# A change to a kernel

A Trainium2 kernel in raw Bass. Each change is traced through the code before it is run; then its result is given, and at the end why.

## The inputs

From the reference program:

~~~python
kernel_name = 'mk_hybrid_d1_jaxref_r8_083d00'
~~~

The reference program's inputs, by name, type and shape:

~~~text
L0_attn_a_x: float32 [32, 256, 128]
L0_attn_a_rel_pos: float32 [16, 256]
L0_attn_a_in_proj_w: float32 [384, 128]
L0_attn_a_in_proj_b: float32 [384]
L0_attn_a_out_w: float32 [128, 128]
L0_attn_a_out_b: float32 [128]
L0_attn_a_w1: float32 [512, 128]
L0_attn_a_b1: float32 [512]
L0_attn_a_w2: float32 [128, 512]
L0_attn_a_b2: float32 [128]
L0_attn_a_ln1_g: float32 [128]
L0_attn_a_ln1_b: float32 [128]
L0_attn_a_ln2_g: float32 [128]
L0_attn_a_ln2_b: float32 [128]
L0_attn_b_Wz: float32 [128, 128]
L0_attn_b_bz: float32 [128]
L0_attn_b_Wh: float32 [128, 128]
L0_attn_b_bh: float32 [128]
L0_attn_b_gamma: float32 [128]
L0_attn_b_beta: float32 [128]
L0_ffn_router_w: float32 [8, 128]
L0_ffn_gate_w: float32 [8, 128, 256]
L0_ffn_gate_b: float32 [8, 256]
L0_ffn_up_w: float32 [8, 128, 256]
L0_ffn_up_b: float32 [8, 256]
L0_ffn_down_w: float32 [8, 256, 128]
L0_ffn_down_b: float32 [8, 128]
~~~

## The kernel

This version passes the check below. Parts that the changes do not touch are left out, as marked.

~~~python
import concourse.bass as bass
from concourse import mybir
from contextlib import ExitStack, contextmanager
F32 = mybir.dt.float32
F32R = mybir.dt.float32r
BF16 = mybir.dt.bfloat16
F16 = mybir.dt.float16
I32 = mybir.dt.int32
U32 = mybir.dt.uint32
ALU = mybir.AluOpType
ACT = mybir.ActivationFunctionType
AXX = mybir.AxisListType.X
P = 128
EPS = 1e-5
MASKED = -1.0e30
class Chain:
# ... lines 17 to 20 left out
    def mark(self, instruction):
        self.n += 1
        instruction.then_inc(self.semaphore, 1)
        return self.base + self.n
    def wait(self, value):
        self.engine.wait_ge(self.semaphore, value)
    def step(self, instruction):
        self.wait(self.mark(instruction))
# ... lines 29 to 38 left out
    def sem(name):
        made.append(nc.alloc_semaphore(name=name))
        return made[-1]
# ... lines 42 to 48 left out
        self.H, self.ML = rel_pos.shape
# ... lines 50 to 62 left out
        self.SLOTS = -(-self.TURNS // self.BODY) * self.BODY
def build(nc, ins, out):
    s = Shapes(ins["L0_attn_a_x"], ins["L0_attn_a_rel_pos"], ins["L0_attn_a_w1"], ins["L0_ffn_gate_w"])
    assert s.E == P and s.QT == 2 and s.H == 16 and s.HD == 8 and s.NE == 8
    with ExitStack() as kept:
        xres = kept.enter_context(nc.sbuf_tensor("xres", [P, s.TILES, s.E], F32))
        ident = kept.enter_context(nc.sbuf_tensor("ident", [P, P], F32))
        identb = kept.enter_context(nc.sbuf_tensor("identb", [P, P], BF16))
# ... lines 71 to 78 left out
        region = Region(kept.enter_context(nc.sbuf_tensor("region", [P, s.REGION], F32)),
                        kept.enter_context(nc.sbuf_tensor("region_r", [P, s.REGION_R], F32R)))
# ... lines 81 to 90 left out
class Region:
    def __init__(self, words, words_r):
        self.words = {F32: words, F32R: words_r}
    def user(self):
        taken = {F32: 0, F32R: 0}
        def part(n, dt=F32):
            at = taken[dt]
# ... lines 98 to 101 left out
class Dispatch:
    def __init__(self, nc, ctx, s, tag, w, share):
        self.nc, self.s, self.w, self.share, self.last = nc, s, w, share, 0
        def sb(name, shape, dt=F32):
            return ctx.enter_context(nc.sbuf_tensor(tag + name, shape, dt))
# ... lines 107 to 122 left out
    def number(self, ch, m):
        ch.wait(self.last)
# ... lines 125 to 134 left out
    def members(self, ch):
        ch.wait(self.last)
        return self.nc.vector.tensor_tensor(self.member[:], self.hot[:, 0], self.hot[:, 1], ALU.add)
    def below(self, dif):
        first = self.sorted[:, :, 0:1].broadcast_to([P, self.s.TILES, 8])
# ... lines 140 to 155 left out
    def add_base(self, ch, ranks):
        ch.wait(self.last)
        self.then(ch, self.nc.vector.tensor_tensor(self.pos[:], ranks[:, 0:4 * self.s.NE].rearrange("p (t e) -> p t e", e=self.s.NE),
                                                   self.per_expert(self.base[:]), ALU.add))
        ch.wait(self.last)
# ... lines 161 to 166 left out
    def sum_places(self, ch):
        ch.wait(self.last)
# ... lines 169 to 176 left out
    def pick_places(self, ch, ring):
        ch.wait(self.last)
        return self.nc.vector.tensor_copy(self.index[:, ring], self.index_f[:])
def slot_tables(nc, ctx, s, tag, w):
    def sb(name, shape, dt=F32):
        return ctx.enter_context(nc.sbuf_tensor(tag + name, shape, dt))
    NE, ST, V = s.NE, s.SLOTS, nc.vector
# ... lines 184 to 190 left out
    def make(ch):
        tilesf = w["tilesf"][:]
        ch.mark(V.tensor_copy(w["pad_at"][:], w["base"][:]))
        ch.step(V.tensor_tensor(count[:], w["base"][:], w["caps"][:], ALU.subtract))
        ch.mark(V.memset(unit[:], 1.0))
# ... lines 196 to 198 left out
        ch.step(V.tensor_tensor_scan(ends[:], unit[:], tiles_f[:], 0.0, ALU.mult, ALU.add))
        ch.step(V.tensor_tensor(ge[:], per_slot(tilesf), across(ends[0:1, :]), ALU.is_ge))
        ch.step(V.reduce_sum(ex_f[:], ge[:], AXX))
        ch.step(V.tensor_tensor(ge[:], ge[:], across(tiles_f[0:1, :]), ALU.mult))
        ch.step(V.reduce_sum(st_f[:], ge[:], AXX))
        ch.step(V.tensor_tensor(st_f[:], tilesf, st_f[:], ALU.subtract))
        ch.step(V.scalar_tensor_tensor(st_f[:], ex_f[:], float(s.CAP // s.Q), st_f[:], ALU.mult, ALU.add))
        ch.step(V.tensor_scalar(st_f[:], st_f[:], float(s.Q), None, ALU.mult))
# ... lines 207 to 209 left out
        ch.step(V.tensor_tensor(fours, fours, w["bits"][:].rearrange("p (a u) -> p a u", a=1).broadcast_to([1, ST // 4, 4]), ALU.mult))
        ch.step(V.reduce_sum(ex_w[:], fours, AXX))
        ch.step(V.tensor_copy(ex_h[:], ex_w[:]))
        ch.step(V.scalar_tensor_tensor(ex_w[:, 0:ST // 4 - 1], ex_h[:, 1:ST // 4], float(NE ** 4), ex_h[:, 0:ST // 4 - 1],
                                       ALU.mult, ALU.add))
        return V.tensor_copy(w["expert"][:], ex_w[:])
    return make
def attention(nc, ctx, s, ins, xres, ident, identb, w, z, region, share, slots_dram, pads_dram):
    H, HD, FF, B = s.H, s.HD, s.FF, s.B
    LANE = 32
    PAIRS = H // 2
    SLOTS = LANE // HD
    VW = 32
# ... lines 223 to 229 stand in the diff
    def sem(name):
        return ctx.enter_context(nc.semaphore(name))
    wqkv = sb("wqkv", [P, 3 * s.E])
    bqk = sb("bqk", [P, 2])
# ... lines 234 to 243 left out
    bias32 = part(2 * len(ON_DVE) * BK).rearrange("p (h q) -> p h q", q=BK)
    biashi = sb("biashi", [P, max(1, 2 * len(ON_PE)), BK], F32R)
    biaslo = sb("biaslo", [P, max(1, 2 * len(ON_PE)), BK], F32R)
    identr = sb("identr", [P, P], F32R)
    biasb = part(H * P).bitcast(BF16).rearrange("p (h q) -> p h q", q=2 * P)
    neghalf = sb("neghalf", [P, 4])
    qs, ks = [[part(8 * P, F32R).rearrange("p (j q) -> p j q", q=2 * P) for n in range(RING)] for _ in range(2)]
    vaug = sb("vaug", [P, RING, 2, H, VW])
    zeros = sb("zeros", [2 * H, 2 * P])
# ... lines 253 to 256 left out
    def plain(j):
        return slice(2 * ON_DVE.index(j), 2 * ON_DVE.index(j) + 2)
    def parts(j):
        return slice(2 * ON_PE.index(j), 2 * ON_PE.index(j) + 2)
    x_dram = ins["L0_attn_a_x"].rearrange("b (t p) e -> p (b t) e", p=P)
    with ExitStack() as c2:
        def sb2(name, shape, dt=F32):
            return c2.enter_context(nc.sbuf_tensor(name, shape, dt))
        def sem2(name):
            return c2.enter_context(nc.semaphore(name))
# ... lines 267 to 276 left out
        relpad = sb2("relpad", [H, 3 * P])
        hank = sb2("hank", [P, H, 2 * P])
# ... lines 279 to 300 left out
        with nc.Block() as block:
# ... lines 302 to 379 left out
            def _(dve):
# ... lines 381 to 386 left out
                def take_bias(j):
# ... lines 388 to 391 left out
                    else:
                        ch.step(nc.vector.tensor_copy(biashi[:, parts(j), 0:2 * P], src))
                        nc.vector.tensor_tensor(biaslo[:, parts(j), 0:2 * P], src, biashi[:, parts(j), 0:2 * P].bitcast(F32),
                                                ALU.subtract).then_inc(bias_taken, 1)
# ... lines 396 to 418 left out
                nc.vector.tensor_scalar(bvrows[:], ones[:], bvcol[:], None, ALU.mult).then_inc(taken, 1)
# ... lines 420 to 424 left out
                ch.step(nc.vector.tensor_scalar(w1[:], w1[:], gcol[:, 2:3], None, ALU.mult))
                ch.step(nc.vector.tensor_copy(w1hi[:], w1[:]))
                nc.vector.tensor_tensor(w1lo[:], w1[:], w1hi[:].bitcast(F32), ALU.subtract)
# ... lines 428 to 435 left out
            def _(pe):
# ... lines 437 to 446 left out
                for c in range(4):
                    last = nc.tensor.transpose(pw[0][:, c * P:(c + 1) * P], wrow[:, c, :], ident[:])
                last.then_inc(full, 1)
                for c in range(4):
                    nc.tensor.transpose(pw[1][:, c * P:(c + 1) * P], wrow[:, 4 + c, :], ident[:])
                for c in range(4):
                    last = nc.tensor.transpose(pw[2][:, c * P:(c + 1) * P], w2row[:, c * P:(c + 1) * P], ident[:])
# ... lines 454 to 457 left out
                nc.tensor.transpose(pw[3][:, s.E:s.E + s.NE], rrow[:], ident[0:s.NE, 0:s.NE])
# ... lines 459 to 471 left out
                pe.wait_ge(filled, 2)
    xn = sb("xn", [P, 2, s.E])
    xnT = sb("xnT", [P, 2 * P])
# ... lines 475 to 481 stand in the diff
    rs = sb("rs", [P, RING, 2, 2])
    stats2 = sb("stats2", [P, 2, 6])
# ... lines 484 to 491 stand in the diff
    later = ExpertWeights(nc, ctx, s, ins, ident, w, region)
    tables = slot_tables(nc, ctx, s, "first_", w)
    outT = sb("outT", [P, 2, 512])
    rden = sb("rden", [P, 2 * H, 1])
# ... lines 496 to 506 left out
    max_banks = ctx.enter_context(nc.psum_tensor("max_banks", [P, 2, 512], F32))
    bankTW = ctx.enter_context(nc.psum_tensor("bankTW", [P, 2, 512], F32))
    bankO = ctx.enter_context(nc.psum_tensor("bankO", [P, 2, 512], F32))
    def bankT(lo=0, hi=512):
        return bankTW[:, 0, lo:hi]
    def bankW(lo=0, hi=512):
        return bankTW[:, 1, lo:hi]
    T_full, T_free, W_full, W_free = sem("T_full"), sem("T_free"), sem("W_full"), sem("W_free")
# ... lines 515 to 521 stand in the diff
    arg2_ready, rs2_ready = sem("arg2_ready"), sem("rs2_ready")
    xm_ready, ysum_ready = sem("xm_ready"), sem("ysum_ready")
    xm_high, arg3_ready, rs3_ready, d_normed = sem("xm_high"), sem("arg3_ready"), sem("rs3_ready"), sem("d_normed")
    d_compared, d_sorted, d_exped, d_chosen, d_placed, d_relabelled = (
# ... lines 526 to 532 left out
    def exists(c):
        return 0 <= c < B
    def uses_of(order, b):
        return [u for u, at in order.items() if exists(b - at) and (u != "rank" or (b - at) % 2 == 1)]
    def use(order, name, c):
        b = c + order[name]
        return sum(len(uses_of(order, e)) for e in range(FIRST, b)) + uses_of(order, b).index(name)
    def useT(name, c):
        return use(T_USES, name, c)
# ... lines 542 to 544 left out
    OFF_PE = tuple(j for j in range(PAIRS) if j not in ON_PE)
    def wait_exp(engine, c, j):
        if j in ON_PE:
# ... lines 548 to 552 left out
    def some(n):
        return n > 0
# ... lines 555 to 558 left out
    def rows(h):
        return slice(LANE * (h % 4), LANE * (h % 4 + 1))
# ... lines 561 to 566 left out
    with nc.Block() as block:
        @block.tensor
        def _(pe):
            def takeT(name, c):
                n = useT(name, c)
                if some(n):
                    pe.wait_ge(T_free, n)
            def takeW(name, c):
                n = useW(name, c)
                if some(n):
                    pe.wait_ge(W_free, n)
            def norm_T(c):
# ... lines 579 to 582 left out
                for t in range(2):
                    last = nc.tensor.transpose(bankW(t * P, (t + 1) * P), xn[:, t, :], ident[:])
                last.then_inc(W_full, 1)
            def project_q(c):
# ... lines 587 to 590 left out
                nc.tensor.matmul(bankT(0, 2 * P), wqkv[:, 0:s.E], xnT[:], start=True, stop=True).then_inc(T_full, 1)
# ... lines 592 to 598 left out
                                            start=True, stop=True)
                last.then_inc(W_full, 1)
            def max_T(c, n):
                if not exists(c):
# ... lines 603 to 610 stand in the diff
                if some(8 * c + j):
                    pe.wait_ge(maxed_free, 8 * c + j)
                for hh in range(2):
                    h = 2 * j + hh
                    nc.tensor.matmul(max_banks[:, hh, 0:P], biasb[:, h, P:2 * P], identb[:], start=True, stop=False,
                                     skip_group_check=True)
                    nc.tensor.matmul(max_banks[:, hh, P:2 * P], biasb[:, h, 0:P], identb[:], start=False, stop=False,
                                     skip_group_check=True)
                    nc.tensor.matmul(max_banks[:, hh, 2 * P:BK], biasb[:, h, 0:P], identb[:], start=False, stop=False,
                                     skip_group_check=True)
            def bias_of_scores(c, j):
                if not exists(c) or j not in ON_PE:
                    return
                pe.wait_ge(scores_free, 8 * c + j)
                for hh in range(2):
                    h = 2 * ON_PE.index(j) + hh
                    nc.tensor.matmul(score_banks[:, hh, 0:BK], identr[:], biashi[:, h, :], start=True, stop=False,
                                     skip_group_check=True)
                    nc.tensor.matmul(score_banks[:, hh, 0:BK], identr[:], biaslo[:, h, :], start=False, stop=False,
                                     skip_group_check=True)
            def for_max(n, j, second):
                for hh in range(2):
                    h = 2 * j + hh
                    if second:
                        last = nc.tensor.matmul(max_banks[:, hh, 2 * P:BK], qs[n][rows(h), h // 4, 0:P],
                                                ks[n][rows(h), h // 4, 0:P], start=False, stop=True, skip_group_check=True)
                    else:
                        last = nc.tensor.matmul(max_banks[:, hh, 0:2 * P], qs[n][rows(h), h // 4, P:2 * P],
                                                ks[n][rows(h), h // 4, :], start=False, stop=True, skip_group_check=True)
                return last
            def for_scores(n, j, second):
                on_pe = j in ON_PE
                for hh in range(2):
                    h = 2 * j + hh
                    if second:
                        last = nc.tensor.matmul(score_banks[:, hh, 2 * P:BK], ks[n][rows(h), h // 4, P:2 * P],
                                                qs[n][rows(h), h // 4, P:2 * P],
                                                start=not on_pe, stop=True, skip_group_check=on_pe)
                    else:
                        last = nc.tensor.matmul(score_banks[:, hh, 0:2 * P], ks[n][rows(h), h // 4, 0:P], qs[n][rows(h), h // 4, :],
                                                start=not on_pe, stop=True, skip_group_check=on_pe)
                return last
            def fill(c, n, j, c_max, n_max, j_max):
                assert (j - j_max) % 2 == 1
                bias_of_scores(c, j)
                bias_for_max(c_max, j_max)
# ... lines 657 to 663 stand in the diff
                    if exists(c_max):
                        last_max = for_max(n_max, j_max, second)
                    if exists(c):
                        last = for_scores(n, j, second)
                if exists(c_max):
                    last_max.then_inc(maxed_full, 1)
                if exists(c):
                    last.then_inc(scores_full, 1)
            def weigh(c, n, g):
                if not exists(c):
                    return
                if g == 0:
                    pe.wait_ge(W_free, useW("project", c) + 1)
                if g % 2 == 0 and some(2 * c - 1 + g // 2):
                    pe.wait_ge(O_taken, 2 * c - 1 + g // 2)
                wait_exp(pe, c, 2 * g + 1)
                lo = (g % 2) * 2 * P
                for kt in range(2):
                    for i in range(4):
                        h = 4 * g + i
                        out, cols = (lo, slice(0, 2 * P)) if kt == 0 else (lo + P, slice(2 * P, BK))
                        last = nc.tensor.matmul(bankO[VW * i:VW * (i + 1), g // 2, out:lo + 2 * P], vaug[:, n, kt, h, :],
                                                p32[:, (h // 2) % 4, h % 2, cols], start=(kt == 0), stop=(kt == 1),
                                                skip_group_check=True)
                last.then_inc(weighed, 1)
            def turn(c):
# ... lines 690 to 693 left out
                for g in range(QUADS):
                    lo = (g % 2) * 2 * P
                    last = nc.tensor.transpose(bankT(g * P, (g + 1) * P), outT[:, g // 2, lo:lo + P], ident[:])
                last.then_inc(T_full, 1)
                takeW("ot", c)
                for g in range(QUADS):
                    lo = (g % 2) * 2 * P + P
                    last = nc.tensor.transpose(bankW(g * P, (g + 1) * P), outT[:, g // 2, lo:lo + P], ident[:])
                last.then_inc(W_full, 1)
            def out_T(c):
# ... lines 704 to 707 left out
                for t in range(2):
                    last = nc.tensor.transpose(bankT(t * P, (t + 1) * P), onrm[:, t, :], ident[:])
                last.then_inc(T_full, 1)
            def out_proj(c):
                if not exists(c):
                    return
                pe.wait_ge(T_free, useT("oT", c) + 1)
# ... lines 715 to 719 left out
            def mlp_T(c):
# ... lines 721 to 726 left out
                last.then_inc(T_full, 1)
            def mlp_up_0(c):
                if not exists(c):
                    return
                pe.wait_ge(T_free, useT("xmT", c) + 1)
# ... lines 732 to 739 left out
            def mlp_up_1(c):
# ... lines 741 to 750 left out
                last.then_inc(T_full, 1)
            def mlp_down(c, t):
                if not exists(c):
                    return
                if t == 0:
                    pe.wait_ge(T_free, useT("up", c) + 1)
# ... lines 757 to 762 left out
            def row_T(c):
# ... lines 764 to 767 left out
                for t in range(2):
                    last = nc.tensor.transpose(bankT(t * P, (t + 1) * P), d.rows[:, c % DEPTH, t, 0:s.E], ident[:])
                last.then_inc(T_full, 1)
            def router(c):
                if not exists(c):
                    return
                pe.wait_ge(T_free, useT("row", c) + 1)
# ... lines 775 to 782 left out
                    return
                pe.wait_ge(d_chosen, m + 1)
                takeW("rank", c)
                d.rank(bankW(0, 5 * s.NE)).then_inc(W_full, 1)
# ... lines 787 to 797 stand in the diff
                mlp_up_1(b - 2)
                mlp_up_0(b - 2)
                fill(b, n, 4, b + 1, after, 7)
                row_T(b - 4)
                weigh(b, n, 0)
                router(b - 4)
# ... lines 804 to 814 stand in the diff
                mlp_down(b - 2, 0)
            for b in BODIES:
                body(b, b % RING)
            pe.wait_ge(scores_free, 8 * B)
            later.turn_biases(pe, score_banks[:, 0, :])
# ... lines 820 to 825 stand in the diff
                if some(c - RING + 1):
                    dve.wait_ge(xl_ready, c - RING + 1)
                    dve.wait_ge(xn_ready, c - RING + 1)
                for t in range(2):
                    ch.mark(nc.vector.bn_stats(stats[:, t, :], tile(c, t)))
                ch.wait(ch.base + ch.n)
            def norm_moments(c, n):
                if not exists(c):
                    return
                for t in range(2):
                    last = ch.mark(nc.vector.bn_aggr(mv[:, n, t, :], stats[:, t, :]))
                ch.wait(last)
                if some(c):
                    dve.wait_ge(rs1_ready, c)
                nc.vector.tensor_scalar(arg[:, 0, :], mv[:, n, :, 1], 1.0, EPS, ALU.mult, ALU.add)
                nc.vector.tensor_scalar(arg[:, 1, :], mv[:, n, :, 1], 1.0 + EPS, EPS * EPS, ALU.mult, ALU.add).then_inc(arg1_ready, 1)
            def take_q(c):
                if not exists(c):
                    return
                dve.wait_ge(hi_ready, 2 * c + 1)
                nc.vector.scalar_tensor_tensor(lo[:, 0, :], bankT(0, 2 * P), bqk[:, 0:1], hi[:, 0, :].bitcast(F32),
                                               ALU.add, ALU.subtract).then_inc(T_free, 1)
            def take_k(c):
                if not exists(c):
                    return
# ... lines 851 to 876 stand in the diff
                dve.wait_ge(scores_full, 8 * c + j + 1)
                i = ON_DVE.index(j)
                if i >= 2:
                    wait_exp(dve, c, ON_DVE[i - 2])
                elif some(c):
                    wait_exp(dve, c - 1, ON_DVE[i - 2])
                nc.vector.tensor_tensor(ebuf[:, half_of_ebuf(c, j), :, :], score_banks[:, :, 0:BK], bias32[:, plain(j), :],
                                        ALU.add).then_inc(scores_free, 1)
            def normalise(c):
                if not exists(c):
                    return
                dve.wait_ge(T_full, useT("ot", c) + 1)
                dve.wait_ge(W_full, useW("ot", c) + 1)
                turned = bankTW[:].rearrange("p t (h c) -> p (t h) c", c=VW)
                ch.step(nc.vector.reciprocal(rden[:], turned[:, :, HD:HD + 1]))
                for t, free in ((0, T_free), (1, W_free)):
                    nc.vector.tensor_tensor(onrm[:, t, :].rearrange("p (h d) -> p h d", d=HD), turned[:, t * H:(t + 1) * H, 0:HD],
                                            rden[:, t * H:(t + 1) * H, :].broadcast_to([P, H, HD]), ALU.mult).then_inc(free, 1)
            def second_norm(c, n):
# ... lines 896 to 899 left out
                if some(c):
# ... lines 901 to 905 left out
                for t in range(2):
                    last = ch.mark(nc.vector.bn_stats(stats2[:, t, :], y1[:, t, :]))
                ch.wait(last)
            def second_moments(c):
                if not exists(c):
                    return
                for t in range(2):
                    last = ch.mark(nc.vector.bn_aggr(mv2[:, t, :], stats2[:, t, :]))
                ch.wait(last)
                if some(c):
                    dve.wait_ge(rs2_ready, c)
                nc.vector.tensor_scalar(arg2[:], mv2[:, :, 1], 1.0, EPS, ALU.mult, ALU.add).then_inc(arg2_ready, 1)
# ... lines 918 to 924 left out
            def take_low_xm(c):
# ... lines 926 to 928 left out
                nc.vector.tensor_tensor(xmlo[:], bankT(0, 2 * P), xmhi[:].bitcast(F32), ALU.subtract).then_inc(T_free, 1)
            def row_stats(c):
                if not exists(c):
                    return
                dve.wait_ge(W_free, useW("down", c) + 1)
                if some(c):
                    dve.wait_ge(d_normed, c)
                for t in range(2):
                    ch.mark(nc.vector.bn_stats(stats3[:, t, :], tile(c, t)))
            def row_moments(c):
                if not exists(c):
                    return
                ch.wait(ch.base + ch.n)
                for t in range(2):
                    last = ch.mark(nc.vector.bn_aggr(mv3[:, t, :], stats3[:, t, :]))
                ch.wait(last)
                nc.vector.tensor_scalar(arg3[:], mv3[:, :, 1], 1.0, EPS, ALU.mult, ALU.add).then_inc(arg3_ready, 1)
# ... lines 946 to 964 left out
            def place_a(c):
                if group(c) is None:
                    return
                dve.wait_ge(W_full, useW("rank", c) + 1)
                d.add_base(ch, bankW(0, 5 * s.NE))
                d.move_base(bankW(0, 5 * s.NE)).then_inc(W_free, 1)
# ... lines 971 to 976 left out
            def place_d(c):
# ... lines 978 to 982 left out
                        dve.wait_ge(scattered[k][m % 2], 64 * (m // 2))
                dve.wait_ge(d_normed, 2 * m + 2)
                d.label(2 * m % DEPTH, m)
# ... lines 986 to 1027 stand in the diff
            tables(ch).then_inc(tabled, 1)
            wait_exp(dve, B - 1, PAIRS - 1)
            d.below(exps).then_inc(d_sorted, 1)
            later.take_biases(dve, score_banks[:, 0, :])
# ... lines 1032 to 1035 left out
            ch.step(nc.vector.tensor_scalar(z["z_cols"][:, 2:3], z["z_cols"][:, 0:1], -1.0, None, ALU.mult))
            ch.wait(ch.base + ch.n)
        @block.scalar
        def _(act):
            def take_norm(c):
# ... lines 1041 to 1043 left out
                nc.scalar.copy(xnT[:], bankW(0, 2 * P)).then_inc(W_free, 1)
            def take_upper_q(c):
                if not exists(c):
                    return
                if some(c):
                    act.wait_ge(spread, 16 * COPIES * c)
                act.wait_ge(T_full, useT("project", c) + 1)
                nc.scalar.activation(hi[:, 0, :], bankT(0, 2 * P), ACT.Identity, bias=bqk[:, 0:1]).then_inc(hi_ready, 1)
            def take_values(c):
# ... lines 1053 to 1055 left out
                if some(c - RING + 1):
                    act.wait_ge(weighed, 4 * (c - RING + 1))
                nc.scalar.copy(vaug[:, c % RING, :, :, 0:HD], bankW(2 * P, 4 * P).rearrange("p (t h d) -> p t h d", t=2, d=HD))
            def take_upper_k(c):
# ... lines 1060 to 1072 stand in the diff
                if j % 2 == 0 and some(4 * c + j // 2 - 1):
                    act.wait_ge(weighed, 4 * c + j // 2 - 1)
                if j in ON_PE:
                    act.wait_ge(scores_full, 8 * c + j + 1)
                    nc.scalar.activation(p32[:, j % 4, :, :], score_banks[:, :, 0:BK], ACT.Exp).then_inc(scores_free, 1)
                else:
                    act.wait_ge(scores_free, 8 * c + j + 1)
                    nc.scalar.activation(p32[:, j % 4, :, :], ebuf[:, half_of_ebuf(c, j), :, :], ACT.Exp).then_inc(exped, 1)
            def take_O(c, half):
                if not exists(c):
                    return
                if half == 0 and some(c):
                    act.wait_ge(W_full, useW("ot", c - 1) + 1)
                act.wait_ge(weighed, 4 * c + 2 * half + 2)
                nc.scalar.copy(outT[:, half, :], bankO[:, half, :]).then_inc(O_taken, 1)
            def take_xmT(c):
                if not exists(c):
                    return
                act.wait_ge(T_full, useT("xmT", c) + 1)
                if some(c):
                    act.wait_ge(W_full, useW("up", c - 1) + 1)
                    act.wait_ge(T_full, useT("up", c - 1) + 1)
                nc.scalar.copy(xmhi[:], bankT(0, 2 * P)).then_inc(xm_high, 1)
# ... lines 1096 to 1103 left out
            def take_up_1(c):
                if not exists(c):
                    return
                act.wait_ge(T_full, useT("up", c) + 1)
# ... lines 1108 to 1110 left out
                last.then_inc(T_free, 1)
            def take_oT(c):
                if not exists(c):
                    return
                act.wait_ge(T_full, useT("oT", c) + 1)
                nc.scalar.copy(oT[:], bankT(0, 2 * P)).then_inc(T_free, 1)
            def take_rowT(c):
                if not exists(c):
                    return
                act.wait_ge(T_full, useT("row", c) + 1)
                if some(c):
                    act.wait_ge(W_full, useW("router", c - 1) + 1)
                nc.scalar.copy(dT[:], bankT(0, 2 * P)).then_inc(T_free, 1)
            def take_logits(c):
                if not exists(c):
                    return
                act.wait_ge(W_full, useW("router", c) + 1)
                if c % 2 == 0 and c >= 2:
                    act.wait_ge(d_compared, c // 2)
# ... lines 1130 to 1156 stand in the diff
                    act.wait_ge(pads_made, 2)
                    act.dma_start(slots_dram[s.NE * s.CAP:s.NE * (s.CAP + s.Q), :].rearrange("(n p) c -> p n c", p=P),
                                  pad_rows_sb).then_inc(pads_left, 16)
            act.wait_ge(d_sorted, 1)
            nc.scalar.activation(exps, exps, ACT.Exp).then_inc(d_exped, 1)
        @block.sync
        def _(sp):
            def spread_slot(n, src, c, slot):
                dst = (qs, ks)[c][n]
                sp.dma_start(dst[slot:P:SLOTS, :, :].bitcast(F32), src[:, c, :].bitcast(F32)).then_inc(spread, 16)
            def spread_projected(c, n):
                if not exists(c):
                    return
                if some(c - RING + 1):
                    sp.wait_ge(scores_full, 8 * (c - RING + 1))
                for part in range(2):
                    sp.wait_ge(hi_ready, 2 * c + 1 + part)
                    for slot in UPPER[part]:
                        spread_slot(n, hi, part, slot)
                sp.dma_start(qs[n][SLOTS - 1:P:LANE // 2, :, :].bitcast(F32), zeros[:]).then_inc(spread, 16)
                sp.wait_ge(T_free, useT("project", c) + 1)
                spread_slot(n, lo, 0, LOWER[0])
                sp.wait_ge(W_free, useW("project", c) + 1)
                spread_slot(n, lo, 1, LOWER[1])
# ... lines 1181 to 1190 stand in the diff
                spread_max(b + 1, after)
            for b in BODIES:
                body(b, b % RING)
            sp.wait_ge(weighed, 4 * B)
# ... lines 1195 to 1211 left out
        def _(pool):
            ch = Chain(pool, gchain)
            def roots(c, n):
# ... lines 1215 to 1217 left out
                if some(c - RING + 1):
                    pool.wait_ge(xn_ready, c - RING + 1)
                    pool.wait_ge(xl_ready, c - RING + 1)
                nc.gpsimd.tensor_tensor(rs[:, n].rearrange("p a t -> p (a t)"), arg[:].rearrange("p a t -> p (a t)"),
                                        neghalf[:], ALU.pow).then_inc(rs1_ready, 1)
            def norm_apply(c, n):
# ... lines 1224 to 1226 left out
                if some(c):
                    pool.wait_ge(W_full, useW("norm", c - 1) + 1)
                for t in range(2):
                    last = nc.gpsimd.tensor_scalar(xn[:, t, :], tile(c, t), mv[:, n, t, 0:1], rs[:, n, 1, t:t + 1],
                                                   ALU.subtract, ALU.mult)
                last.then_inc(xn_ready, 1)
            def normed_input(c, n):
                if not exists(c):
                    return
                if some(c - RING + 1):
                    pool.wait_ge(W_free, useW("att", c - RING) + 1)
                for t in range(2):
                    last = nc.gpsimd.tensor_scalar(xlb[:, n, t, :], tile(c, t), mv[:, n, t, 0:1], rs[:, n, 0, t:t + 1],
                                                   ALU.subtract, ALU.mult)
# ... lines 1241 to 1253 left out
            def second_apply(c):
# ... lines 1255 to 1257 left out
                if some(c):
                    pool.wait_ge(T_full, useT("xmT", c - 1) + 1)
# ... lines 1260 to 1263 left out
            def biased_input(c):
# ... lines 1265 to 1270 left out
                ch.wait(last)
# ... lines 1272 to 1317 left out
            def body(b, n):
                after, before = (n + 1) % RING, (n - 1) % RING
# ... lines 1320 to 1343 left out
class ExpertWeights:
    def __init__(self, nc, ctx, s, ins, ident, w, region):
        self.nc, self.s, self.ins, self.ident, self.w = nc, s, ins, ident, w
        NE, EF, E = s.NE, s.EF, s.E
# ... lines 1348 to 1355 left out
        self.loaded, self.small, self.turned = (
            ctx.enter_context(nc.semaphore(n)) for n in ("experts_loaded", "biases_loaded", "biases_turned"))
# ... lines 1358 to 1376 left out
    def split(self, dve, ch):
# ... lines 1378 to 1382 left out
        ch.wait(last)
def pad_rows(engine, s, w, slots_dram, pads_dram, experts, padded):
    for e in experts:
        first = engine.value_load(w["pad_at"][0:1, e:e + 1], min_val=0, max_val=s.NE * s.CAP - s.Q)
        engine.dma_start(slots_dram[bass.ds(first, s.Q), :], pads_dram[e * s.Q:(e + 1) * s.Q, :]).then_inc(padded, 16)
def run_dispatched(nc, s, tag, ident, w, slots_dram, choice_dram):
    NE, EF, E, ST = s.NE, s.EF, s.E, s.TURNS
# ... lines 1390 to 1393 left out
    with phase(nc) as (ctx, new_sem):
        def sb(name, shape, dt=F32):
            return ctx.enter_context(nc.sbuf_tensor(tag + name, shape, dt))
        def sem(name):
            return new_sem(tag + name)
        def pb(name, n):
            return [ctx.enter_context(nc.psum_tensor(f"{tag}{name}{i}", [P, 512], F32)) for i in range(n)]
# ... lines 1401 to 1417 left out
        with nc.Block() as block:
# ... lines 1419 to 1428 left out
            def _(pe):
# ... lines 1430 to 1436 left out
                def gate_up(i):
# ... lines 1438 to 1441 left out
                    for f in range(NF):
                        if i >= 2:
                            pe.wait_ge(hid_done, i * NF + (f + 1 - 2 * NF))
                        for k in range(2):
                            at = slice(k * EF + f * P, k * EF + (f + 1) * P)
# ... lines 1447 to 1474 left out
            def _(act):
                def high(i):
# ... lines 1477 to 1479 left out
                    nc.scalar.copy(xhi[:, i % 2, :], bx[i % 2][:, 0:2 * P]).then_inc(hi_done, 1)
                def upper_weights(i, e):
                    if i >= 2:
                        act.wait_ge(gu_full, i * NF - 2)
                    nc.scalar.copy(whi[:, i % 2, :], w["hi"][:, bass.ds(e, 1), :].rearrange("p a f -> p (a f)")).then_inc(wh_ready, 1)
# ... lines 1485 to 1502 left out
            def _(dve):
                def low(i, e):
# ... lines 1505 to 1512 left out
                    nc.vector.tensor_tensor(xlo[:, i % 2, :], bx[i % 2][:, 0:2 * P], xhi[:, i % 2, :].bitcast(F32),
                                            ALU.subtract).then_inc(lo_done, 1)
# ... lines 1515 to 1541 left out
            def _(sp):
                for i in range(ST):
# ... lines 1544 to 1546 left out
                    first = sp.value_load(w["table"][0:1, i:i + 1], min_val=0, max_val=s.NE * s.CAP + (s.NE - 1) * s.Q)
# ... lines 1548 to 1552 left out
def combine(nc, s, xres, share, choice_dram, out):
    E, TILES, N = s.E, s.TILES, s.N
# ... lines 1555 to 1594 left out
def recurrence(nc, s, ins, xres, ident, w, consts, shares, slots_dram, pads_dram, choice_dram):
    E, B, S, NE = s.E, s.B, s.S, s.NE
    share = shares[0]
    DEPTH = s.DEPTH
    with phase(nc) as (ctx, sem):
        def sb(name, shape, dt=F32):
            return ctx.enter_context(nc.sbuf_tensor(name, shape, dt))
# ... lines 1602 to 1622 left out
        halves = sem("z_halves")
# ... lines 1624 to 1664 left out
        with nc.Block() as block:
            @block.vector
            def _(dve):
# ... lines 1668 to 1677 left out
                def statistics(i, q):
# ... lines 1679 to 1692 left out
                    ch.wait(ch.base + ch.n)
# ... lines 1694 to 1696 left out
                    ch.wait(last)
                    nc.vector.tensor_scalar(arg[:, q, :], mv[:, q, :, 1], 1.0, EPS, ALU.mult, ALU.add).then_inc(ready, 1)
# ... lines 1699 to 1707 left out
                def scan(b, q, valued):
                    ch.wait(valued)
                    nc.vector.tensor_tensor_scan(hs[:, q, :], keep[:, q, :], val[:], 0.0, ALU.mult, ALU.add).then_inc(scanned, 1)
# ... lines 1711 to 1730 left out
                nc.vector.memset(half[:], -0.5).then_inc(halves, 1)
                nc.vector.scalar_tensor_tensor(centre[:], ident[:], -1.0 / E, gamma[:, 0, :], ALU.add, ALU.mult).then_inc(centred, 1)
# ... lines 1733 to 1761 left out
            def _(pool):
                ch = Chain(pool, gchain)
                pool.wait_ge(halves, 1)
# ... lines 1765 to 1786 left out
            def _(pe):
# ... lines 1788 to 1820 left out
                def router(b, ranked):
# ... lines 1822 to 1826 left out
                    for t in range(2):
                        at = (2 * (b % 2) + t) * NE
# ... lines 1829 to 1849 left out
            def _(act):
                def normalise(b, q):
# ... lines 1852 to 1854 left out
                    for t in range(2):
                        last = nc.scalar.activation(xl[:, b % 3, t, :], tile(b, t), ACT.Identity, bias=shift[:, q, t:t + 1],
                                                    scale=rs[:, q, t:t + 1])
                    last.then_inc(normed, 1)
                def take_x(b, q):
# ... lines 1860 to 1862 left out
                    nc.scalar.copy(xT[:, q, :], bx[q][:, 0:2 * P]).then_inc(x_taken, 1)
# ... lines 1864 to 1871 left out
                def take_logits(b):
# ... lines 1873 to 1875 left out
                    at = 2 * (b % 2)
                    nc.scalar.copy(d.logits[:, at:at + 2, :].rearrange("p t e -> p (t e)"), br[:, at * NE:(at + 2) * NE]
                                   ).then_inc(d_logits_taken, 1)
                def norm_outputs(b, q, i):
# ... lines 1880 to 1883 left out
                    for t in range(2):
                        last = nc.scalar.activation(zn[:, q, t, :], bx[q][:, (2 + t) * P:(3 + t) * P], ACT.Identity,
                                                    scale=rs[:, i % 2, 2 + t:3 + t])
# ... lines 1887 to 1898 left out
                def take(b):
# ... lines 1900 to 1902 left out
                    nc.scalar.copy(dT[:], bd[:, 0:2 * P]).then_inc(d_x_taken, 1)
# ... lines 1904 to 1960 left out
~~~

## The check

Each version is built for the chip and then run in the instruction-level simulator with its race detector on. The run must end, and the outputs must be finite and agree with the reference within bounds. A version can fail by a data race, a semaphore race, a deadlock, NaN or inf, wrong values, a read of memory that it has not written, or a refusal by the build. The simulator fills memory that was never written with NaN and refuses most reads of bytes that still belong to an earlier tile.

## Change 1, to the kernel above

~~~diff
--- before.py
+++ after.py
@@ -223,7 +223,7 @@
     RING = 3
     QUADS = H // 4
     BK = 3 * P
-    ON_PE = (3, 6)
+    ON_PE = ()
     ON_DVE = tuple(j for j in range(PAIRS) if j not in ON_PE)
     def sb(name, shape, dt=F32):
         return ctx.enter_context(nc.sbuf_tensor(name, shape, dt))
@@ -475,7 +475,6 @@
     xlb = sb("xlb", [P, RING, 2, s.E])
     hi, lo = (part(4 * P, F32R).rearrange("p (c q) -> p c q", c=2) for _ in range(2))
     maxhi = sb("maxhi", [H, 2 * P], F32R)
-    maxlo = sb("maxlo", [H, 2 * P], F32R)
     stats = sb("stats", [P, 2, 6])
     mv = sb("mv", [P, RING, 2, 2])
     arg = sb("arg", [P, 2, 2])
@@ -484,8 +483,10 @@
     mv2 = sb("mv2", [P, 2, 2])
     arg2 = sb("arg2", [P, 2])
     rs2 = sb("rs2", [P, 2])
-    mx = sb("mx", [P, RING, H, 3])
-    mq = sb("mq", [P, H])
+    mx = sb("mx", [P, 2, H], BF16)
+    copied = sb("copied", [P, H, BK], BF16)
+    fold = sb("fold", [P, H, 2, P // 2], BF16)
+    FOLDS = ((0, 3), (3, 6), (6, 8))
     ebuf = sb("ebuf", [P, 2, 2, BK])
     exps = ebuf[:].rearrange("p n h q -> p (n h q)")[:, 0:8 * s.TILES].rearrange("p (t e) -> p t e", e=8)
     p32 = part(8 * BK).rearrange("p (n h q) -> p n h q", n=4, h=2)
@@ -515,7 +516,7 @@
     scores_full, scores_free = sem("scores_full"), sem("scores_free")
     maxed_full, maxed_free = sem("maxed_full"), sem("maxed_free")
     spread, max_spread = sem("spread"), sem("max_spread")
-    hi_ready, lo_ready, maxhi_ready, max_ready = sem("hi_ready"), sem("lo_ready"), sem("maxhi_ready"), sem("max_ready")
+    hi_ready, lo_ready, folded, max_ready = sem("hi_ready"), sem("lo_ready"), sem("folded"), sem("max_ready")
     exped, weighed, O_taken = sem("exp_done"), sem("pv_done"), sem("O_taken")
     arg1_ready, rs1_ready, xn_ready, xlb_ready, xl_ready = (sem("arg1_ready"), sem("rs1_ready"), sem("xn_ready"),
                                                             sem("xlb_ready"), sem("xl_ready"))
@@ -603,8 +604,8 @@
                     return
                 pe.wait_ge(max_ready, c + 1)
                 takeT("max", c)
-                nc.tensor.transpose(bankTW[0:H, 0, 0:P], mx[:, n, :, 2], ident[:])
-                nc.tensor.transpose(bankTW[0:H, 0, P:2 * P], mq[:], ident[:]).then_inc(T_full, 1)
+                nc.tensor.matmul(bankTW[0:H, 0, 0:P], mx[:, 1, :], identb[:], start=True, stop=True)
+                nc.tensor.matmul(bankTW[0:H, 0, P:2 * P], mx[:, 0, :], identb[:], start=True, stop=True).then_inc(T_full, 1)
             def bias_for_max(c, j):
                 if not exists(c):
                     return
@@ -657,7 +658,7 @@
                 if exists(c_max) and j_max == 0:
                     pe.wait_ge(spread, 16 * COPIES * (c_max + 1))
                 if exists(c) and j == 0:
-                    pe.wait_ge(max_spread, 32 * (c + 1))
+                    pe.wait_ge(max_spread, 16 * (c + 1))
                 if exists(c) and some(8 * c + j):
                     pe.wait_ge(scores_free, 8 * c + j)
                 for second in (False, True):
@@ -787,11 +788,11 @@
             def body(b, n):
                 after, before = (n + 1) % RING, (n - 1) % RING
                 fill(b, n, 0, b + 1, after, 3)
+                weigh(b - 1, before, 3)
                 mlp_down(b - 3, 1)
+                fill(b, n, 1, b + 1, after, 4)
                 mlp_T(b - 2)
-                fill(b, n, 1, b + 1, after, 4)
                 project_kv(b + 2)
-                weigh(b - 1, before, 3)
                 fill(b, n, 2, b + 1, after, 5)
                 turn(b - 1)
                 fill(b, n, 3, b + 1, after, 6)
@@ -804,11 +805,11 @@
                 fill(b, n, 5, b + 2, before, 0)
                 out_T(b - 1)
                 norm_T(b + 3)
-                max_T(b + 1, after)
+                weigh(b, n, 1)
                 rank(b - 5)
                 fill(b, n, 6, b + 2, before, 1)
                 out_proj(b - 1)
-                weigh(b, n, 1)
+                max_T(b + 1, after)
                 project_q(b + 3)
                 fill(b, n, 7, b + 2, before, 2)
                 weigh(b, n, 2)
@@ -820,6 +821,7 @@
         @block.vector
         def _(dve):
             ch = Chain(dve, vchain)
+            marks = {}
             def norm_stats(c):
                 if not exists(c):
                     return
@@ -851,26 +853,40 @@
                 dve.wait_ge(hi_ready, 2 * c + 2)
                 nc.vector.scalar_tensor_tensor(lo[:, 1, :], bankW(0, 2 * P), bqk[:, 1:2], hi[:, 1, :].bitcast(F32),
                                                ALU.add, ALU.subtract).then_inc(W_free, 1)
-            def reduce_max(c, n, j):
-                if not exists(c):
-                    return
-                dve.wait_ge(maxed_full, 8 * c + j + 1)
-                places = 4 * (2 * j % 4) + j // 2
-                nc.vector.reduce_max(mx[:, n, places:places + 5:4, :],
-                                     max_banks[:, :, 0:BK].rearrange("p h (k c) -> p h k c", k=3), AXX).then_inc(maxed_free, 1)
-            def merge_max(c, n):
-                if not exists(c):
-                    return
+            def fold_keys(c, g):
+                if not exists(c):
+                    return
+                first, past = FOLDS[g]
+                dve.wait_ge(maxed_free, 8 * c + past)
+                at = slice(2 * first, 2 * past)
+                marks[g] = ch.mark(nc.vector.tensor_tensor(copied[:, at, P:2 * P], copied[:, at, 0:P], copied[:, at, P:2 * P], ALU.max))
+            def fold_half(c, g):
+                if not exists(c):
+                    return
+                first, past = FOLDS[g]
+                at = slice(2 * first, 2 * past)
+                halves = copied[:, at, P:BK].rearrange("p h (q c) -> p h q c", q=2)
+                ch.wait(marks[g])
+                nc.vector.tensor_tensor(fold[:, at, :, :], halves[:, :, :, 0:P // 2], halves[:, :, :, P // 2:P],
+                                        ALU.max).then_inc(folded, 1)
+            def fold_on(c, width):
+                if not exists(c):
+                    return
+                if width == P // 4:
+                    dve.wait_ge(folded, len(FOLDS) * (c + 1))
+                else:
+                    ch.wait(marks[P // 2])
+                two = fold[:].rearrange("p h q c -> p (h q) c")
+                marks[2 * width] = ch.mark(nc.vector.tensor_tensor(two[:, :, 0:width], two[:, :, 0:width], two[:, :, width:2 * width],
+                                                                   ALU.max))
+            def reduce_max(c, width):
+                if not exists(c):
+                    return
+                ch.wait(marks[2 * width])
                 if some(c):
-                    dve.wait_ge(maxhi_ready, c)
-                dve.wait_ge(maxed_free, 8 * c + 8)
-                nc.vector.tensor_tensor(mq[:], mx[:, n, :, 0], mx[:, n, :, 1], ALU.max).then_inc(max_ready, 1)
-            def take_max(c):
-                if not exists(c):
-                    return
-                dve.wait_ge(maxhi_ready, c + 1)
-                nc.vector.scalar_tensor_tensor(maxlo[:], bankTW[0:H, 0, 0:2 * P], -1.0, maxhi[:].bitcast(F32),
-                                               ALU.mult, ALU.subtract).then_inc(T_free, 1)
+                    dve.wait_ge(T_full, useT("max", c - 1) + 1)
+                nc.vector.reduce_max(mx[:].rearrange("p q (g a) -> p a g q", g=4),
+                                     fold[:].rearrange("p (a g) q c -> p a g q c", g=4)[:, :, :, :, 0:width], AXX).then_inc(max_ready, 1)
             def add_mask(c, j):
                 if not exists(c) or j not in ON_DVE:
                     return
@@ -986,42 +1002,41 @@
                 d.pick_places(ch, m % 2).then_inc(d_placed, 1)
             def body(b, n):
                 after, before = (n + 1) % RING, (n - 1) % RING
-                reduce_max(b + 1, after, 3)
                 add_mask(b, 0)
+                fold_keys(b + 1, 0)
                 finish(b - 3)
+                fold_half(b + 1, 0)
+                add_mask(b, 1)
+                norm_stats(b + 3)
                 take_low_xm(b - 2)
                 sort(b - 5)
-                reduce_max(b + 1, after, 4)
-                add_mask(b, 1)
-                norm_stats(b + 3)
                 take_k(b + 2)
                 add_mask(b, 2)
-                reduce_max(b + 1, after, 5)
+                norm_moments(b + 3, n)
+                row_stats(b - 3)
+                add_mask(b, 3)
                 normalise(b - 1)
-                reduce_max(b + 1, after, 6)
-                add_mask(b, 3)
-                norm_moments(b + 3, n)
                 number(b - 5)
-                row_stats(b - 3)
+                add_mask(b, 4)
+                fold_keys(b + 1, 1)
+                row_moments(b - 3)
                 pick(b - 5)
-                reduce_max(b + 1, after, 7)
-                add_mask(b, 4)
-                merge_max(b + 1, after)
+                fold_half(b + 1, 1)
                 members(b - 5)
-                row_moments(b - 3)
+                fold_keys(b + 1, 2)
+                fold_half(b + 1, 2)
                 add_mask(b, 5)
-                reduce_max(b + 2, before, 0)
-                place_a(b - 5)
-                take_max(b + 1)
-                reduce_max(b + 2, before, 1)
+                fold_on(b + 1, P // 4)
+                fold_on(b + 1, P // 8)
+                reduce_max(b + 1, P // 8)
                 add_mask(b, 6)
                 second_norm(b - 1, before)
+                place_a(b - 5)
                 second_moments(b - 1)
+                take_q(b + 3)
+                add_mask(b, 7)
                 place_b(b - 5)
-                reduce_max(b + 2, before, 2)
-                add_mask(b, 7)
                 place_c(b - 5)
-                take_q(b + 3)
                 place_d(b - 5)
             for b in BODIES:
                 body(b, b % RING)
@@ -1060,13 +1075,21 @@
                 if not exists(c):
                     return
                 nc.scalar.activation(hi[:, 1, :], bankW(0, 2 * P), ACT.Identity, bias=bqk[:, 1:2]).then_inc(hi_ready, 1)
+            def copy_for_max(c, j):
+                if not exists(c):
+                    return
+                act.wait_ge(maxed_full, 8 * c + j + 1)
+                g = sum(j >= past for first, past in FOLDS)
+                if some(c) and j == FOLDS[g][0]:
+                    act.wait_ge(folded, len(FOLDS) * (c - 1) + g + 1)
+                nc.scalar.copy(copied[:, 2 * j:2 * j + 2, :], max_banks[:, :, 0:BK]).then_inc(maxed_free, 1)
             def take_max(c):
                 if not exists(c):
                     return
                 act.wait_ge(T_full, useT("max", c) + 1)
                 if some(c):
-                    act.wait_ge(max_spread, 32 * c)
-                nc.scalar.activation(maxhi[:], bankTW[0:H, 0, 0:2 * P], ACT.Copy, scale=-1.0).then_inc(maxhi_ready, 1)
+                    act.wait_ge(max_spread, 16 * c)
+                nc.scalar.activation(maxhi[:], bankTW[0:H, 0, 0:2 * P], ACT.Copy, scale=-1.0).then_inc(T_free, 1)
             def exponentials(c, j):
                 if not exists(c):
                     return
@@ -1130,27 +1153,35 @@
                 nc.scalar.copy(d.logits[:, c % 2 * 2:c % 2 * 2 + 2, :].rearrange("p t e -> p (t e)"),
                                bankW(0, 2 * s.NE)).then_inc(W_free, 1)
             def body(b):
-                exponentials(b - 1, 7)
+                copy_for_max(b + 1, 3)
+                take_O(b - 1, 1)
+                exponentials(b, 0)
+                copy_for_max(b + 1, 4)
                 take_xmT(b - 2)
-                exponentials(b, 0)
                 take_values(b + 2)
                 take_upper_k(b + 2)
-                take_O(b - 1, 1)
                 exponentials(b, 1)
+                copy_for_max(b + 1, 5)
                 exponentials(b, 2)
-                exponentials(b, 3)
+                copy_for_max(b + 1, 6)
                 take_up_1(b - 2)
                 take_up_0(b - 2)
+                exponentials(b, 3)
                 take_rowT(b - 4)
+                copy_for_max(b + 1, 7)
+                exponentials(b, 4)
                 take_logits(b - 4)
-                exponentials(b, 4)
+                copy_for_max(b + 2, 0)
                 take_oT(b - 1)
                 take_norm(b + 3)
+                exponentials(b, 5)
+                take_O(b, 0)
+                copy_for_max(b + 2, 1)
                 take_max(b + 1)
-                exponentials(b, 5)
                 exponentials(b, 6)
-                take_O(b, 0)
                 take_upper_q(b + 3)
+                copy_for_max(b + 2, 2)
+                exponentials(b, 7)
             for b in BODIES:
                 body(b)
                 if b == 0:
@@ -1181,10 +1212,8 @@
             def spread_max(c, n):
                 if not exists(c):
                     return
-                sp.wait_ge(maxhi_ready, c + 1)
+                sp.wait_ge(T_free, useT("max", c) + 1)
                 sp.dma_start(qs[n][SLOTS - 1:P:LANE, :, :].bitcast(F32), maxhi[:].bitcast(F32)).then_inc(max_spread, 16)
-                sp.wait_ge(T_free, useT("max", c) + 1)
-                sp.dma_start(qs[n][SLOTS - 1 + LANE // 2:P:LANE, :, :].bitcast(F32), maxlo[:].bitcast(F32)).then_inc(max_spread, 16)
             def body(b, n):
                 after, before = (n + 1) % RING, (n - 1) % RING
                 spread_projected(b + 2, before)
~~~

### Trace

1. Hunks in order.
- `ON_PE = ()`: all eight pairs use `ebuf`, `bias32` and `exped`.
- `maxlo` and `mq` go. `mx` becomes [P,2,16] bf16. New are `copied` [P,16,384] bf16, `fold` [P,16,2,64] bf16 and `FOLDS`.
- `maxhi_ready` is replaced by `folded`.
- `max_T`: two bf16 matmuls with `identb` into `bankTW[0:H, 0]`.
- `fill`: `max_spread` counts 16 per block.
- PE body: `weigh(b-1,3)`, `mlp_T`, `weigh(b,1)` and `max_T` move; `rank` now precedes `max_T`.
- DVE: `fold_keys`, `fold_half`, `fold_on` and a new `reduce_max` replace three functions; body reordered.
- ACT: `copy_for_max` increments `maxed_free`; `take_max` increments `T_free`; body reordered.
- SP: one DMA in `spread_max`.

2. Space. SBUF gains `copied` 16·384·2 = 12288 bytes and `fold` 16·2·64·2 = 4096. It loses `biashi` and `biaslo`, each from 4 to 1 rows of 1536 bytes (9216 in all), `maxlo` 1024, `mq` 64, and `mx` 576 → 64. Net: 16384 − 10816 = 5568 bytes. `bias32` takes `part(2 * len(ON_DVE) * BK)`, from 4608 to 6144 words of `region`. `s.REGION`, the bound in `part` and the total are left out, so this sum cannot be formed.

3. Operands. The matmuls have bf16 `mx[:, q, :]` (128×16) stationary, bf16 `identb` moving, fp32 PSUM out. The second `start=True` clears bits of the bank, not data, as the Trainium skill page "PSUM — Partial Sum Buffer" states, and nothing accumulates there. `copy_for_max` reads PSUM fp32 and writes SBUF bf16. All DVE fold operands are SBUF from partition 0. Shapes agree: [P,heads,128], [P,heads,2,64], [P,32,width], and [P,4,4,2,16] reduced to [P,4,4,2].

4. Layout. Max bank columns 0:128 and 128:256 are query tile 1 against both key tiles; 256:384 is query tile 0. After `fold_keys`, `halves` q=0 is tile 1 and q=1 is tile 0, so `mx[:, 1, :]` to columns 0:P matches the old `mx[:, n, :, 2]`. Head h = 4a+g lands at place 4g+a; the old `places` gave head 2j the place 4·(h%4) + h//4, the same. Widths run 64 → 32 → 16, then the reduce over 16. The max is rounded to bf16, exact through the identity matmul, and one shift per query and head divides out in `normalise`.

5. Is `copied` ordered? `fold_keys(c,g)` waits `maxed_free ≥ 8c+3, 8c+6, 8c+8`, which the copies of those pairs raise. `fold_half` waits `marks[g]`. The overwrite by block c waits `folded ≥ 3(c−1)+g+1` at j = 0, 3, 6: for c=1 that is 1, 2, 3, the increments of `fold_half(0,g)`. Both directions are closed.

6. `fold` and `mx`. `fold_on(c,32)` waits `folded ≥ 3(c+1)`. It stores `marks[64]`; `fold_on(c,16)` waits `marks[P // 2]` = `marks[64]` and stores `marks[32]`; `reduce_max` waits `marks[32]`. Can `fold_half(c+1,0)` overwrite `fold` under `reduce_max(c)`? It waits on `marks[0]` of `fold_keys(c+1,0)`, a later DVE instruction on the same in-order queue. `mx` is rewritten after `T_full ≥ useT("max", c−1)+1` and read after `max_ready ≥ c+1`. No gap appears.

7. Removed waits. The old `maxhi_ready` guards are replaced by step 6 and by `sp.wait_ge(T_free, useT("max", c) + 1)`. One increment of `T_free` per "max" use remains, now from ACT. `take_max(c)` waits `max_spread ≥ 16c` before rewriting `maxhi`; each DMA is waited before the next issues, so 16, 32, 48 are unambiguous. Partitions `SLOTS - 1:P:LANE // 2` are still written by the `zeros` DMA, so the old `maxlo` rows hold zero. Does that DMA precede the `maxhi` DMA? `max_ready` descends from `for_max(c, 0)`, which waited `spread ≥ 16·COPIES·(c+1)`.

8. Order of bank uses. PE order for T: xmT, ot, up, row, oT, max, project, as before. For W: down, project, ot, up, router, norm, rank, att, also unchanged. `T_USES` and `W_USES` are left out, but neither sequence moved.

9. Deadlock, body b, fill by fill.
- fill 0: needs `copy_for_max(b+1,2)` and `add_mask(b−1,7)` of the previous body, and `max_spread` from `take_max(b)`. `weigh(b−1,3)` needs `exponentials(b−1,7)`, last in the previous ACT body.
- fill 1: needs copy 3 (first on ACT; `folded` from the previous body) and `add_mask(b,0)`. `take_O(b−1,1)` needs `weighed ≥ 4b`, issued before fill 1.
- `mlp_T` feeds `take_xmT`, which ACT reaches after copy 4; `take_low_xm` follows. `project_kv` feeds `take_upper_k`, then `take_k`, before `add_mask(b,2)`.
- fill 3 needs copy 5 and `add_mask(b,2)`; `turn(b−1)` needs `take_O(b−1,1)` and `take_k`. `mlp_up_1` needs `normalise`, after `add_mask(b,3)`, which needs only fill 3 and `exponentials(b,1)`. `row_stats(b−3)` waits on the "down" free from `finish`, whose body is left out.
- fill 4 needs copy 6, ahead of `take_up_1` on ACT. `row_T` needs `take_up_1`; `router` needs `take_rowT` and `take_up_0`.
- fill 5 needs copy 7 and `add_mask(b,4)`. `fold_keys(b+1,2)` needs copy 7 only. `copy_for_max(b+2,0)` needs `fold_half(b+1,0)`, done early.
- `weigh(b,1)` needs `exponentials(b,3)` and `O_taken ≥ 2b−1`. `rank` needs `take_norm`, reached after `take_oT`.
- fill 6 needs `copy_for_max(b+2,0)` and `add_mask(b,5)`. `out_proj` needs `place_a`.

10. Does that last wait close a cycle? DVE order is `add_mask(b,6)`, `second_norm(b−1)`, `place_a(b−5)`. PE order is `rank(b−5)`, fill 6, `out_proj(b−1)`. `out_proj` writes the "att" use of bank W: `normed_input` waits `W_free ≥ useW("att", c − RING) + 1`. The printed increments of `W_free` belong to norm, project, ot, router and rank. `second_norm(c, n)` builds `y1` for the same block c = b−1 and precedes `bn_stats` on it, so it is the consumer of "att"; its waits (896 to 905) and `takeW("att")` (715 to 719) are left out. In the old order `place_a` came before `second_norm`.

11. With numbers. `uses_of` counts "rank" only when `(b − at) % 2 == 1` and the block exists, so b−5 = 1, b = 6 is the first case, with `out_proj(5)` existing if B > 5. `rank(1)` takes W as use n and raises `W_full` to n+1. "att" of block 5 is use n+1, and `takeW` waits `W_free ≥ n+1`. Each use is freed once, in sequence; the free of use n is `d.move_base(...).then_inc(W_free, 1)` in `place_a(1)`. DVE reaches `place_a(1)` only after `second_norm(5)`, which needs the result of `out_proj(5)`. PE waits on DVE, DVE waits on PE. ACT's next `W_free` increment, in a later body, needs PE to advance; `take_max(7)` stalls first on `T_full`. Nothing else raises the count.

12. Remaining places. `take_q(b+3)` before `add_mask(b,7)` needs `take_upper_q`, reached after `exponentials(b,6)`; `weighed ≥ 4b+2` comes from `weigh(b,1)`, so this would resolve. In bodies 0 to 5 no rank exists and `out_proj` follows the free from `take_norm`. The tail `d.below(exps)` waits for exp of pair 7, which follows pair 6 on ACT.

13. Weighing. The new buffers are ordered and the layout agrees. The space growth of step 2 cannot be judged and would be met at build if it overflowed. The cycle of steps 10 and 11 holds on every schedule once body 6 runs with a rank and block 5, and it rests on the printed orders and the counting of uses. No race appears in the earlier bodies. The run is expected to stop with PE in `out_proj(5)` and DVE in `second_norm(5)`.

Verdict before the run: it deadlocks (chance of passing: 6 in 100).

### Result

The version deadlocked.

~~~text
DeadlockException: Deadlock detected!
simulate(): machine quiescent with 14 timeline(s) still parked — deadlock:
  Core 0: PE waits for ACT, ACT waits for PE.
  The program has branches, so an instruction said to be still to come may never run.
  Core 0: PE is stuck at I-2005 (Matmult, kernel.py:718): W_free (Sem121) is 42 and must be >= 43. ACT I-12126 (Activation, kernel.py:1124) would add 1, but comes 28 instructions after I-12081, where ACT is stuck; 197 more instructions would add to it.
  Core 0: ACT is stuck at I-12081 (EventSemaphore, just before kernel.py:1092): T_full (Sem118) is 41 and must be >= 42. PE I-2010 (Matmult, kernel.py:608) would add 1, but comes 4 instructions after I-2005, where PE is stuck; 182 more instructions would add to it.
  Core 0: SP is stuck at I-14048 (DMACopy, kernel.py:1216): T_free (Sem119) is 41 and must be >= 42. ACT I-12082 (Activation, kernel.py:1092) would add 1, but comes 1 instruction after I-12081, where ACT is stuck; 182 more instructions would add to it.
  Core 0: PL is stuck at I-14714 (TensorTensor, kernel.py:1282): arg2_ready (Sem140) is 5 and must be >= 6. DVE I-8770 (TensorScalarPtr, kernel.py:933) would add 1, but comes 11 instructions after I-8754, where DVE is stuck; 26 more instructions would add to it.
  Core 0: DVE is stuck at I-8754 (EventSemaphore, just before kernel.py:919): W_full (Sem
~~~

## Trying a fix

Steps 10 and 11 found it: PE stands at I-2005 with `W_free` 42 of 43, DVE at I-8754 inside `second_norm`. `arg2_ready` 5 of 6 (Pool's wait) fits block 5; ACT and SP stall behind `max_T`. The DVE line is cut after `W_full`. Moving `place_a` ahead of `second_norm` restores bank order.

~~~diff
--- before.py
+++ after.py
@@ -1031,6 +1031,6 @@
                 reduce_max(b + 1, P // 8)
                 add_mask(b, 6)
+                place_a(b - 5)
                 second_norm(b - 1, before)
-                place_a(b - 5)
                 second_moments(b - 1)
                 take_q(b + 3)
~~~

PE issues `rank(b-5)` before fill 6, so `place_a` after `add_mask(b, 6)` finds its result and frees bank W before `out_proj` needs it; `max_T` then follows and releases ACT and SP. No count or buffer changes. Blocks 0 to 5 showed no race before the stall. What remains open is a fault in the later blocks or the tail, where `region` and the left-out `Dispatch` bodies come into play, or the bf16 maxima's effect on the values. Chance of passing: 84 in 100.

The patched version passed the check.

The passing run confirms that freeing the rank use before `second_norm` ends the deadlock, and that no later fault or wrong value shows in the simulator; the patched version was not run on a chip. The swap cures the fault and gives up only the place of `place_a` behind `second_norm`. By the printed orders, a place ahead of `add_mask(b, 6)` would also serve, since PE issues `rank` before fill 6.

## Why change 1 failed

The deciding rule comes from the code: bank W passes from use to use by count, and `takeW` holds PE until `W_free` reaches the index of its use. So a DVE instruction that waits for a later use of the bank must not precede the one that frees an earlier use. Before the change, `place_a` stood ahead of `second_norm` and kept this order. A chip would hang too (not run): the Trainium skill page "Debugging Trainium Hangs" lists unsatisfiable semaphore waits as a cause of hangs.

The trace in hindsight. The forecast before the first run was right, and steps 10 and 11 decided it. One detail of step 9 was false: `weigh(b,1)` does not wait on `O_taken`, since that wait is issued only when `g % 2 == 0`; `O_taken ≥ 2b−1` is the wait of `weigh(b,0)`. This did not affect the verdict. Step 10 rested on left-out lines for the waits in `second_norm` and `out_proj`, and step 11 on the left-out order of uses and on B > 5; the message and the pass of the patched version bear them out. The space doubt of step 2 is settled: the kernel built. The wait in `row_stats` left open in step 9 is settled for the simulator by the patched version, which keeps that order.

To carry over. When an engine's body is reordered in a kernel that hands a PSUM bank from use to use by counted full/free semaphores, check that no engine waits for a later use of the bank before it frees an earlier one, and that no such wait closes a cycle through another engine. Trace a trip in which the occasional use (here the rank of odd blocks) exists.
